# A change to a kernel

A Trainium2 kernel in raw Bass. Each change is traced through the code before it is run; then its result is given, and at the end why.

## The inputs

From the reference program:

~~~python
kernel_name = 'mk_adj_preln_d4_adj_r2_5cfa3b'
~~~

The reference program's inputs, by name, type and shape:

~~~text
x: float32 [8, 1024, 128]
adj: int32 [8, 1024, 1024]
L0_gnn_W: float32 [256, 128]
L0_gnn_b: float32 [128]
L1_gnn_W: float32 [128, 128]
L1_gnn_a: float32 [256, 1]
L2_gnn_W: float32 [128, 128]
L2_gnn_a: float32 [256, 1]
L3_gnn_Wq: float32 [128, 128]
L3_gnn_bq: float32 [128]
L3_gnn_Wk: float32 [128, 128]
L3_gnn_bk: float32 [128]
L3_gnn_Wv: float32 [128, 128]
L3_gnn_bv: float32 [128]
L3_gnn_Wo: float32 [128, 128]
L3_gnn_bo: float32 [128]
~~~

## The kernel

This version passes the check below. Parts that the changes do not touch are left out, as marked.

~~~python
import concourse.bass as bass
from concourse import mybir
# ... lines 3 to 8 stand in the diff
ACT = mybir.ActivationFunctionType
AX = mybir.AxisListType.X
B, N, C = 8, 1024, 128
P = 128
T = N // P
# ... lines 14 to 20 stand in the diff
HUGE = 3e38
ALPHA = (0.0, 0.2)
TERMS = ((0, 0), (0, 1), (0, 2), (1, 0), (1, 1), (2, 0))
KQ = D * len(TERMS)
# ... lines 25 to 31 stand in the diff
LN_STEPS = 5 + 3 * NEWTON + 1
def apart(eng):
    eng.nop(nofuse=True)
class Count:
    def __init__(self, sem, per):
        self.sem, self.per = sem, per
    def of(self, g, n):
        return g * self.per + n
    def before(self, g, n):
        return g * self.per + (n - self.per)
def not_first(g):
    return not isinstance(g, int) or g > 0
class Chain:
    def __init__(self, count, g, n=0):
        self.sem, self.count, self.g, self.n = count.sem, count, g, n
    def next(self):
        self.n += 1
        assert self.n <= self.count.per
        return self.count.of(self.g, self.n)
def build(nc, x, adj, W0, b0, W1, a1, W2, a2, Wq, bq, Wk, bk, Wv, bv, Wo, bo, out):
    ctx = ExitStack()
    with ctx:
        def sb(name, shape, dt=F32):
            return ctx.enter_context(nc.sbuf_tensor(name, shape, dt))
        def sem(name):
            return ctx.enter_context(nc.semaphore(name))
        def count(name, per):
            return Count(sem(name), per)
        ident = sb("ident", [P, P])
# ... lines 61 to 67 stand in the diff
        wadd = [sb("wadd1", [P, C + 2]), sb("wadd2", [P, C + 2])]
# ... lines 69 to 76 left out
        xA = sb("xA", [P, T, C])
# ... lines 78 to 84 stand in the diff
        agg = sb("agg", [P, 2, C])
# ... lines 86 to 88 left out
        outT = sb("outT", [P, 2, N])
        xn = outT[:, 0, :].rearrange("p (t c) -> p t c", t=T)
# ... lines 91 to 97 stand in the diff
        erow = sb("erow", [1, N])
# ... lines 99 to 103 left out
        c3row = sb("c3row", [3, N], BF16)
# ... lines 105 to 108 left out
        stackq = U1[:, 0:H * N // 2].bitcast(BF16).rearrange("p (h n) -> p h n", h=H)
        stackk = U1[:, H * N // 2:H * N].bitcast(BF16).rearrange("p (h n) -> p h n", h=H)
# ... lines 111 to 118 left out
        qk = U2[:, 0:2 * N].rearrange("p (b n) -> p b n", b=2)
        qkr = U2[:, 2 * N:4 * N].rearrange("p (b n) -> p b n", b=2)
        PT3 = U2[:, :].rearrange("p (b h n) -> p b h n", b=2, h=GH)
        att = U2[:, 0:N]
# ... lines 123 to 129 stand in the diff
        rdh = sb("rdh", [P, 2, T, GH])
        ps = ctx.enter_context(nc.psum_tensor("ps", [P, 8, HALF], F32))
        hscr = nc.dram_tensor("hscr", (N + 1, C), F32).ap()
        def banks(b):
            return ps[:, b:b + 2, :].rearrange("p b n -> p (b n)")
        def bankb(b):
            return ps[:, b, :].bitcast(BF16)
        ABANK = 7
        OUTB = 4
        MXB = 5
# ... lines 140 to 142 left out
        s_setdve = sem("s_setdve")
        s_setact = sem("s_setact")
        s_zero = sem("s_zero")
        s_ready = sem("s_ready")
        x_loaded = count("x_loaded", 16)
        adjk_loaded = [count("adjk0", 16 * T // 2), count("adjk1", 16 * T // 2)]
        keys_made = count("keys_made", T)
# ... lines 150 to 156 left out
        rows_used = count("rows_used", T)
# ... lines 158 to 168 stand in the diff
        hT_full = count("hT_full", 3)
# ... lines 170 to 186 left out
        pv_full = count("pv_full", 2 * len(ADD_TILES))
# ... lines 188 to 195 left out
        qk_act = count("qk_act", 6)
        qk_dve = count("qk_dve", 4)
        stacked = [count(f"stacked{h}", 16 * STACK_DMAS) for h in range(H)]
# ... lines 199 to 205 stand in the diff
        p_ready = count("p_ready", 2 * 2 * T * 2)
        pv3_done = count("pv3_done", 2 * 2 * T)
        out_evac = count("out_evac", 2 * 2)
# ... lines 209 to 214 left out
        xo_ready = count("xo_ready", 1)
# ... lines 216 to 226 stand in the diff
            col = lambda v: v.rearrange("(n a) -> n a", a=1)
# ... lines 228 to 254 left out
            def load_stacks(g):
                for h in range(H):
                    for side, stack in ((0, stackq), (1, stackk)):
                        if h == 0 and side == 0:
                            sp.wait_ge(pv_full.sem, pv_full.of(g, 2 * len(ADD_TILES)))
                            sp.wait_ge(qk_act.sem, qk_act.of(g, 6))
                            sp.wait_ge(qk_dve.sem, qk_dve.of(g, 4))
# ... lines 262 to 267 stand in the diff
                        sp.wait_ge(mb_made.sem, mb_made.of(g, t - 1))
                    elif not_first(g):
                        sp.wait_ge(mb_made.sem, mb_made.before(g, T - 1 + t))
                    sp.dma_start(adjm[:, t % 2, :], adj[g, t * P:(t + 1) * P, :]).then_inc(adjm_loaded[t % 2].sem, 16)
# ... lines 272 to 286 stand in the diff
            graphs(sp, both, first, last)
        @block.gpsimd
# ... lines 289 to 295 stand in the diff
            pool.wait_ge(s_zero, 16)
            def gather(g):
                for t in range(T):
# ... lines 299 to 303 left out
                    elif not_first(g):
                        pool.wait_ge(rows_used.sem, rows_used.before(g, T - 1 + t))
                    apart(pool)
                    for k in range(S):
                        pool.indirect_dma_start(
# ... lines 309 to 326 stand in the diff
            dve.wait_ge(s_setdve, 3)
            dve.wait_ge(s_setpe, 1)
            V.tensor_copy(wT[:, :, :], ps[:, 0, :].rearrange("p (t n) -> p t n", t=4))
            V.tensor_copy(wtmp[:, :, :], ps[:, 1, 0:2 * P].rearrange("p (t n) -> p t n", t=2)).then_inc(s_setdve, 1)
# ... lines 331 to 372 left out
            def norm_A(g):
                dve.wait_ge(x_loaded.sem, x_loaded.of(g, 16))
                if not_first(g):
                    dve.wait_ge(h_stored.sem, h_stored.before(g, 16))
                if not_first(g):
                    dve.wait_ge(hTA_full.sem, hTA_full.before(g, 2))
                ch = Chain(ch_lnA, g)
# ... lines 380 to 406 stand in the diff
                if t >= 2:
                    dve.wait_ge(aggT_full.sem, aggT_full.of(g, t - 1))
                else:
                    if not_first(g):
# ... lines 411 to 413 left out
            def finish_rows(g, t):
                dve.wait_ge(l0_full.sem, l0_full.of(g, t + 1))
                V.scalar_tensor_tensor(out=xA[:, t, :], in0=ps[:, ABANK, P:2 * P], scalar=0.0, in1=x0[:, t, :],
                                       op0=ALU.max, op1=ALU.add).then_inc(abank_dve.sem, 1)
            def reduce_step(g, t):
# ... lines 419 to 426 stand in the diff
                    dve.wait_ge(erow_full.sem, erow_full.before(g, 1))
                V.tensor_scalar(ecol[:, :], vals[:, :, 0], 0.0, None, ALU.is_equal).then_inc(ch.sem, 1)
                dve.wait_ge(ch.sem, ch.next())
                V.tensor_scalar(nancol[:, :], ecol[:, :], HUGE, HUGE, ALU.mult, ALU.mult).then_inc(ch.sem, 1)
                dve.wait_ge(ch.sem, ch.next())
# ... lines 432 to 438 stand in the diff
                    dve.wait_ge(abank_dve.sem, abank_dve.of(g, T))
                    if not_first(g):
                        dve.wait_ge(hT_full.sem, hT_full.before(g, 3))
                else:
                    dve.wait_ge(x_ready.sem, x_ready.of(g, l))
                    dve.wait_ge(hT_full.sem, hT_full.of(g, l))
                layernorm(ch, xA if l == 0 else xB, xn, lnB).then_inc(ch.sem, 1)
                dve.wait_ge(ch.sem, ch.next())
            def add_cols(g, l):
                dve.wait_ge(proj_act.sem, proj_act.of(g, l + 1))
                ch = Chain(ch_c, g, CH_C * l)
                V.tensor_scalar(dcs[:, 0, :], haug[:, :, C], 1.0 - ALPHA[l], None, ALU.mult)
                V.tensor_scalar(dcs[:, 1, :], haug[:, :, C], ALPHA[l], None, ALU.mult).then_inc(ch.sem, 1)
                dve.wait_ge(ch.sem, ch.next())
            def add_max(g, l):
# ... lines 454 to 482 left out
            def add_logits(g, l):
                dve.wait_ge(ns_ready.sem, ns_ready.of(g, l + 1))
                for jt in range(T):
                    n = l * T + jt
                    dve.wait_ge(bias_full.sem, bias_full.of(g, n + 1))
                    if n >= 2:
                        dve.wait_ge(pt_ready.sem, pt_ready.of(g, n - 1))
                    V.scalar_tensor_tensor(out=Z[:, jt % 2, :], in0=NS, scalar=dcs[:, 0, jt:jt + 1],
                                           in1=banks(2 * (jt % 2)), op0=ALU.max, op1=ALU.add).then_inc(z_ready.sem, 1)
            def add_out(g, l):
# ... lines 493 to 522 left out
            def qkv(g):
# ... lines 524 to 529 left out
                dve.wait_ge(qk_act.sem, qk_act.of(g, 2))
                V.tensor_tensor(qkr[:, 0, :], qk[:, 0, :], parts[:, 0, 0, :], ALU.subtract).then_inc(qk_dve.sem, 1)
                dve.wait_ge(qk_act.sem, qk_act.of(g, 4))
                V.tensor_tensor(qkr[:, 1, :], qk[:, 1, :], parts[:, 1, 0, :], ALU.subtract).then_inc(qk_dve.sem, 1)
# ... lines 534 to 543 stand in the diff
                        for n in range(2):
# ... lines 545 to 548 left out
                            apart(dve)
                            V.tensor_tensor_reduce(
# ... lines 551 to 556 stand in the diff
                V.tensor_tensor(neg, mxp[:, 0, :, :], mxp[:, 1, :, :], ALU.max).then_inc(ch.sem, 1)
                dve.wait_ge(ch.sem, ch.next())
                V.tensor_scalar(m3[:, :, :, 0], neg, -1.0, None, ALU.mult).then_inc(ch.sem, 1)
                dve.wait_ge(ch.sem, ch.next())
# ... lines 561 to 576 left out
            def last_residual(g):
# ... lines 578 to 581 left out
                last.then_inc(xo_ready.sem, 1)
            def stage_B(g, a):
                def beside(what, *args):
                    if a is not None:
# ... lines 586 to 614 stand in the diff
            def first(g):
                norm_A(g)
                for t in range(T):
# ... lines 618 to 625 stand in the diff
            act.wait_ge(s_setdve, 6)
            def evac_hA(g):
                for n in range(2):
                    act.wait_ge(hTA_full.sem, hTA_full.of(g, n + 1))
                    if n == 0:
                        if not_first(g):
                            act.wait_ge(l0_full.sem, l0_full.before(g, T))
                    A.activation(hTA[:, n * HALF:(n + 1) * HALF], ps[:, ABANK, :], ACT.Copy).then_inc(abank_act.sem, 1)
            def evac_agg(g, t):
                act.wait_ge(aggT_full.sem, aggT_full.of(g, t + 1))
# ... lines 636 to 653 stand in the diff
            def add_evac(g, l):
                act.wait_ge(proj_full.sem, proj_full.of(g, l + 1))
                for n, (t0, t1) in enumerate(ADD_TILES):
                    m = t1 - t0
                    last = A.activation(haug[:, t0:t1, 0:C + 2], ps[:, 2 + n, 0:m * (C + 2)].rearrange(
                        "p (t c) -> p t c", t=m), ACT.Copy)
                last.then_inc(proj_act.sem, 1)
                act.wait_ge(ns_full.sem, ns_full.of(g, l + 1))
                if l == 0:
                    if not_first(g):
                        act.wait_ge(o_stored.sem, o_stored.before(g, 16))
                A.activation(NS, banks(0), ACT.Copy).then_inc(ns_ready.sem, 1)
            def add_exp(g, l):
                for jt in range(T):
                    n = l * T + jt
                    act.wait_ge(z_ready.sem, z_ready.of(g, n + 1))
                    kw = dict(bias=dcs[:, 1, jt:jt + 1]) if l else {}
                    A.activation(PT[:, jt, :], Z[:, jt % 2, :], ACT.Exp, **kw).then_inc(pt_ready.sem, 1)
                act.wait_ge(cs_full.sem, cs_full.of(g, l + 1))
                A.activation(colsum[:, :], ps[0:1, 3, 0:AW], ACT.Copy).then_inc(cs_ready.sem, 1)
                if l == 0:
                    act.wait_ge(ym_ready.sem, ym_ready.of(g, 1))
                    A.activation(ye, ym, ACT.Exp).then_inc(ye_ready.sem, 1)
            def qk_evac(g):
# ... lines 678 to 686 left out
                for n in range(2):
                    act.wait_ge(qk_dve.sem, qk_dve.of(g, n + 1))
                    A.activation(parts[:, n, 1, :], qkr[:, n, :], ACT.Copy).then_inc(qk_act.sem, 1)
            def max_rows(g, grp):
                act.wait_ge(m3_full.sem, m3_full.of(g, grp + 1))
# ... lines 692 to 740 stand in the diff
            pe.wait_ge(s_wload, 16 * LOADS)
            pe.wait_ge(s_setdve, 3)
            for n in range(4):
                pe.transpose(ps[:, 0, n * P:(n + 1) * P], wnat[:, n, :], ident[:, :])
# ... lines 745 to 752 left out
            def trans_hA(g):
                pe.wait_ge(hA_ready.sem, hA_ready.of(g, 1))
                for n in range(2):
                    if n == 0:
                        if not_first(g):
                            pe.wait_ge(abank_dve.sem, abank_dve.before(g, T))
                    else:
                        pe.wait_ge(abank_act.sem, abank_act.of(g, 1))
# ... lines 761 to 799 stand in the diff
                    pe.wait_ge(z_ready.sem, z_ready.of(g, 2 * T))
                for t in range(T):
                    last = pe.transpose(ps[:, t // 4, (t % 4) * P:(t % 4 + 1) * P], xn[:, t, :], ident[:, :])
                last.then_inc(hT_full.sem, 1)
            def add_proj(g, l):
# ... lines 805 to 808 left out
                for n, (t0, t1) in enumerate(ADD_TILES):
                    for t in range(t0, t1):
                        o = ps[:, 2 + n, (t - t0) * (C + 2):(t - t0 + 1) * (C + 2)]
                        last = M(o, hT[:, t * P:(t + 1) * P], wadd[l][:, :], start=True, stop=True)
                last.then_inc(proj_full.sem, 1)
# ... lines 814 to 823 stand in the diff
                last.then_inc(c3_full.sem, 1)
# ... lines 825 to 827 left out
                for jt in range(T):
                    if jt >= 2:
# ... lines 830 to 837 stand in the diff
                for jt in range(T):
                    last = M(ps[0:1, 3, 0:AW], ones[:, 0:1], haug[:, jt, :], start=(jt == 0), stop=(jt == T - 1))
# ... lines 840 to 863 left out
            def scores_max(g, h, t):
# ... lines 865 to 870 left out
                for n in range(2):
                    u = (h * T + t) * 2 + n
                    if u >= 2:
                        pe.wait_ge(mx_used.sem, mx_used.of(g, u - 1))
# ... lines 875 to 919 stand in the diff
                    if grp == 0:
                        pe.wait_ge(p_ready.sem, p_ready.of(g, 2 * 2 * T * 2))
                    for t in range(T):
                        last = pe.transpose(ps[:, 2 * grp + t // 4, (t % 4) * P:(t % 4 + 1) * P],
# ... lines 924 to 932 left out
                for t in range(T):
                    o = ps[:, t // 4, (t % 4) * P:(t % 4 + 1) * P]
# ... lines 935 to 975 stand in the diff
# ... lines 976 to 980 left out
    for name in _INS:
        a = np.ascontiguousarray(inputs[name])
        arrays[f"in_{name}"] = a
        args.append(nc.dram_tensor(f"in_{name}", a.shape, mybir.dt.from_np(a.dtype), kind="ExternalInput").ap())
    args.append(nc.dram_tensor("out_x", (B, N, C), F32, kind="ExternalOutput").ap())
    build(nc, *args)
    return run_bass_kernel_spmd(nc, [arrays], core_ids=[0]).results[0]["out_x"]
~~~

## The check

Each version is built for the chip and then run in the instruction-level simulator with its race detector on. The run must end, and the outputs must be finite and agree with the reference within bounds. A version can fail by a data race, a semaphore race, a deadlock, NaN or inf, wrong values, a read of memory that it has not written, or a refusal by the build. The simulator fills memory that was never written with NaN and refuses most reads of bytes that still belong to an earlier tile. The race detector takes semaphore waits and drains, with what follows from them, as order. Queue order serves between TensorE's matmuls and transposes, except in the row-tile case below; on another engine it does not order a compute instruction's write after an earlier compute instruction's read, whatever the distance. It also counts as data races, when nothing orders them, two engines on one PSUM bank and 32-partition quadrant, reads included; two matmuls from different row tiles of one tiling mode into one bank and quadrant; and two Pool instructions in which different Q7 cores both read or both write the same 16 partitions, the cores being counted from each operand's start partition. A wait on an engine's compute instruction covers its earlier compute instructions. Most reads of SBUF or PSUM bytes last written under another tensor's name are refused, padding included.

## Change 1, to the kernel above

~~~diff
--- before.py
+++ after.py
@@ -3,6 +3,7 @@
 from contextlib import ExitStack
 F32 = mybir.dt.float32
 BF16 = mybir.dt.bfloat16
+FP8 = mybir.dt.float8e4
 I32 = mybir.dt.int32
 U32 = mybir.dt.uint32
 ALU = mybir.AluOpType
@@ -14,7 +15,11 @@
 HALF = N // 2
 S = 25
 ROUNDS = (S + 7) // 8
+WB = 4
+NW = N // WB
+TK = 4 + 6 + 2 * (2 * ROUNDS - 1)
 H, D = 8, C // 8
+VW = D + 1
 GH = 4
 EPS = 1e-5
 BIG = 2.0 ** 100
@@ -25,7 +30,8 @@
 KS = KQ + 3
 AW = C + 3
 ADD_TILES = ((0, 3), (3, 6), (6, 8))
-STACK_DMAS = 2 * len(TERMS)
+STACK_DMAS = 2 * len(TERMS) + 1
+LATE = 10
 NEWTON = 3
 LOADS = 16
 CH_C = 1 + 6
@@ -61,7 +67,10 @@
         identb = sb("identb", [P, P], BF16)
         ones = sb("ones", [P, P])
         onesb = sb("onesb", [P, P], BF16)
-        revj = sb("revj", [P, N])
+        wbase = sb("wbase", [P, NW])
+        wbit = sb("wbit", [P, 2, WB], I32)
+        identbig = sb("identbig", [P, P], BF16)
+        ones3 = sb("ones3", [3, N], BF16)
         zrow = sb("zrow", [1, C])
         w0 = sb("w0", [P, 2, C])
         b0r = sb("b0r", [1, C])
@@ -78,7 +87,12 @@
         hA = sb("hA", [P, T, C])
         hTA = sb("hTA", [P, N])
         adjk = sb("adjk", [P, 2, N], I32)
-        key = sb("key", [P, N])
+        word = sb("word", [P, NW])
+        key = sb("key", [P, NW])
+        wtop = sb("wtop", [P, 8 * ROUNDS])
+        wint = sb("wint", [P, 2, 8 * ROUNDS], I32)
+        bits = sb("bits", [P, 2, 8 * ROUNDS * WB], I32)
+        key2 = sb("key2", [P, 8 * ROUNDS * WB])
         vals = sb("vals", [P, T, 8 * ROUNDS])
         idx = sb("idx", [P, T, S], U32)
         rows = sb("rows", [P, 2, S * C])
@@ -91,7 +105,7 @@
         hT = outT[:, 1, :]
         adjm = sb("adjm", [P, 2, N], I32)
         mb = sb("mb", [P, T, N], BF16)
-        mbT = sb("mbT", [P, T, N], BF16)
+        mT = sb("mT", [P, 2, T, N], FP8)
         junk = sb("junk", [P, 2, N], BF16)
         ecol = sb("ecol", [P, T])
         nancol = sb("nancol", [P, T])
@@ -123,7 +137,7 @@
         attT = U2[:, N:2 * N]
         xo = U2[:, 2 * N:3 * N].rearrange("p (t c) -> p t c", t=T)
         parts = sb("parts", [P, 2, 3, N], BF16)
-        vaug = sb("vaug", [P, T, H, 32])
+        vaug = sb("vaug", [P, T, H, VW])
         mxp = sb("mxp", [P, 2, GH, T])
         mneg = sb("mneg", [P, 3, GH, T])
         m3 = sb("m3", [P, GH, T, 4], BF16)
@@ -158,11 +172,11 @@
         aggT_full = count("aggT_full", T)
         l0_full = count("l0_full", T)
         ch_lnA = count("ch_lnA", LN_STEPS)
-        ch_tk = count("ch_tk", T * (2 * ROUNDS - 1))
+        ch_tk = count("ch_tk", T * TK)
         adjm_loaded = [count("adjm0", 16 * T // 2), count("adjm1", 16 * T // 2)]
         mb_made = count("mb_made", T)
-        mbT_full = count("mbT_full", T)
-        mbT_made = count("mbT_made", T)
+        mT_full = count("mT_full", T)
+        mT_made = count("mT_made", T)
         erow_full = count("erow_full", 1)
         erow_ready = count("erow_ready", 1)
         ch_mb = count("ch_mb", 3)
@@ -199,7 +213,7 @@
         mx_full = count("mx_full", H * 2 * T)
         mx_used = count("mx_used", H * 2 * T)
         ch_m = count("ch_m", 2 * 4)
-        m_ready = count("m_ready", 3)
+        m_ready = count("m_ready", 2)
         m3_full = count("m3_full", 2)
         m3_ready = count("m3_ready", H)
         st_full = count("st_full", 2 * 2 * T * 2)
@@ -216,11 +230,12 @@
         o_stored = count("o_stored", 16)
         block = ctx.enter_context(nc.Block())
         def graphs(eng, both, first, last):
-            first(0)
-            both(0)
-            with eng.Fori(1, B - 1) as g:
-                both(g)
-            last(B - 1)
+            first(0, 0)
+            both(0, 0)
+            with eng.Fori(1, B - 2, 2) as g:
+                both(g, 1)
+                both(g + 1, 0)
+            last(B - 1, (B - 1) % 2)
         @block.sync
         def _(sp):
             row = lambda v: v.rearrange("(a n) -> a n", a=1)
@@ -262,6 +277,7 @@
                         for n, term in enumerate(TERMS):
                             sp.dma_start(stack[n * D:(n + 1) * D, h, :],
                                          parts[h * D:(h + 1) * D, side, term[side], :]).then_inc(stacked[h].sem, 16)
+                    sp.dma_start(stackk[KQ:KS, h, :], ones3[:, :]).then_inc(stacked[h].sem, 16)
             def load_M(g):
                 for t in range(T):
                     if t >= 2:
@@ -272,15 +288,15 @@
             def store(g):
                 sp.wait_ge(xo_ready.sem, xo_ready.of(g, 1))
                 sp.dma_start(out[g, :, :].rearrange("(t p) c -> p t c", p=P), xo).then_inc(o_stored.sem, 16)
-            def first(g):
+            def first(g, par):
                 load_A(g)
                 load_M(g)
-            def both(g):
+            def both(g, par):
                 load_A(g + 1)
                 load_stacks(g)
+                load_M(g + 1)
                 store(g)
-                load_M(g + 1)
-            def last(g):
+            def last(g, par):
                 load_stacks(g)
                 store(g)
                 sp.wait_ge(o_stored.sem, 16 * B)
@@ -289,7 +305,7 @@
         def _(pool):
             pool.memset(ident[:, :], 0.0).then_inc(s_ready, 1)
             pool.memset(zrow[:, :], 0.0).then_inc(s_const, 1)
-            pool.iota(revj[:, :].bitcast(I32), pattern=[[-1, N]], base=N, channel_multiplier=0).then_inc(s_ready, 1)
+            pool.iota(wbase[:, :].bitcast(I32), pattern=[[-2 ** WB, NW]], base=2 ** WB * NW, channel_multiplier=0).then_inc(s_ready, 1)
             pool.wait_ge(s_ready, 2)
             pool.affine_select(out=ident[:, :], in_=ident[:, :], compare_op=ALU.not_equal, fill=1.0,
                                base=0, pattern=[[-1, P]], channel_multiplier=1).then_inc(s_ready, 1)
@@ -309,18 +325,24 @@
                             out=rows[:, t % 2, k * C:(k + 1) * C], out_offset=None, in_=hscr[:, :],
                             in_offset=bass.IndirectOffsetOnAxis(ap=idx[:, t, k:k + 1], axis=0),
                         ).then_inc(gathered[t % 2].sem, 16)
-            graphs(pool, lambda g: gather(g + 1), gather, lambda g: None)
+            graphs(pool, lambda g, par: gather(g + 1), lambda g, par: gather(g), lambda g, par: None)
         @block.vector
         def _(dve):
             V = dve
             V.memset(ones[:, :], 1.0)
             V.memset(haug[:, :, :], 1.0)
             V.memset(vaug[:, :, :, :], 1.0)
+            V.memset(ones3[:, :], 1.0)
+            V.memset(ps[:, OUTB, :], 0.0)
+            for b in range(WB):
+                V.memset(wbit[:, 0, b:b + 1], WB - 1 - b)
+                V.memset(wbit[:, 1, b:b + 1], b)
             V.memset(onesb[:, :], 1.0).then_inc(s_setdve, 1)
             dve.wait_ge(s_setdve, 1)
             dve.wait_ge(s_ready, 3)
             V.tensor_copy(identb[:, :], ident[:, :])
-            V.tensor_copy(revj[:, :], revj[:, :].bitcast(I32)).then_inc(s_setdve, 1)
+            V.tensor_scalar(identbig[:, :], ident[:, :], BIG, None, ALU.mult)
+            V.tensor_copy(wbase[:, :], wbase[:, :].bitcast(I32)).then_inc(s_setdve, 1)
             dve.wait_ge(s_setdve, 2)
             dve.wait_ge(s_wload, 16 * LOADS)
             V.tensor_scalar(bqk[:, 0:1], bqk[:, 0:1], 0.25, None, ALU.mult).then_inc(s_setdve, 1)
@@ -380,27 +402,53 @@
                 layernorm(ch, x0, hA, lnA).then_inc(ch.sem, 1)
                 dve.wait_ge(ch.sem, ch.next())
                 V.tensor_scalar(hA[:, :, :], hA[:, :, :], 0.0, None, ALU.max).then_inc(hA_ready.sem, 1)
+            def eight_by_eight(ch, top, keys):
+                for r in range(ROUNDS):
+                    V.max(top[:, 8 * r:8 * r + 8], keys).then_inc(ch.sem, 1)
+                    dve.wait_ge(ch.sem, ch.next())
+                    apart(dve)
+                    if r < ROUNDS - 1:
+                        V.match_replace(keys, top[:, 8 * r:8 * r + 8], keys, 0.0).then_inc(ch.sem, 1)
+                        dve.wait_ge(ch.sem, ch.next())
+                        apart(dve)
             def topk(g, t):
                 dve.wait_ge(adjk_loaded[t % 2].sem, adjk_loaded[t % 2].of(g, 16 * (t // 2 + 1)))
-                ch = Chain(ch_tk, g, t * (2 * ROUNDS - 1))
-                ins = V.scalar_tensor_tensor(out=key[:, :], in0=adjk[:, t % 2, :], scalar=0.0, in1=revj[:, :],
-                                             op0=ALU.not_equal, op1=ALU.mult)
-                ins.then_inc(keys_made.sem, 1)
+                ch = Chain(ch_tk, g, t * TK)
+                a = adjk[:, t % 2, :].rearrange("p (w b) -> p w b", b=WB)
+                V.scalar_tensor_tensor(out=word[:, :], in0=a[:, :, 0], scalar=2.0, in1=a[:, :, 1],
+                                       op0=ALU.mult, op1=ALU.add).then_inc(ch.sem, 1)
+                dve.wait_ge(ch.sem, ch.next())
+                V.scalar_tensor_tensor(out=word[:, :], in0=word[:, :], scalar=2.0, in1=a[:, :, 2],
+                                       op0=ALU.mult, op1=ALU.add).then_inc(ch.sem, 1)
+                dve.wait_ge(ch.sem, ch.next())
+                V.scalar_tensor_tensor(out=word[:, :], in0=word[:, :], scalar=2.0, in1=a[:, :, 3],
+                                       op0=ALU.mult, op1=ALU.add).then_inc(keys_made.sem, 1)
                 dve.wait_ge(keys_made.sem, keys_made.of(g, t + 1))
+                V.scalar_tensor_tensor(out=key[:, :], in0=word[:, :], scalar=0.0, in1=wbase[:, :],
+                                       op0=ALU.is_gt, op1=ALU.mult).then_inc(ch.sem, 1)
+                dve.wait_ge(ch.sem, ch.next())
+                V.tensor_tensor(key[:, :], key[:, :], word[:, :], ALU.add).then_inc(ch.sem, 1)
+                dve.wait_ge(ch.sem, ch.next())
                 apart(dve)
-                for r in range(ROUNDS):
-                    v8 = vals[:, t, 8 * r:8 * r + 8]
-                    last = V.max(v8, key[:, :])
-                    if r == ROUNDS - 1:
-                        last.then_inc(ch.sem, 1)
-                        dve.wait_ge(ch.sem, ch.next())
-                    else:
-                        last.then_inc(ch.sem, 1)
-                        dve.wait_ge(ch.sem, ch.next())
-                        apart(dve)
-                        V.match_replace(key[:, :], v8, key[:, :], 0.0).then_inc(ch.sem, 1)
-                        dve.wait_ge(ch.sem, ch.next())
-                        apart(dve)
+                eight_by_eight(ch, wtop, key[:, :])
+                V.tensor_copy(wint[:, 0, :], wtop[:, :]).then_inc(ch.sem, 1)
+                dve.wait_ge(ch.sem, ch.next())
+                V.tensor_scalar(wint[:, 1, :], wint[:, 0, :], 2, ~3, ALU.logical_shift_right,
+                                ALU.bitwise_and).then_inc(ch.sem, 1)
+                dve.wait_ge(ch.sem, ch.next())
+                spread = lambda v: v.rearrange("p (w a) -> p w a", a=1).broadcast_to([P, 8 * ROUNDS, WB])
+                along = lambda v: v.rearrange("p (a b) -> p a b", a=1).broadcast_to([P, 8 * ROUNDS, WB])
+                bit, place = (bits[:, n, :].rearrange("p (w b) -> p w b", b=WB) for n in range(2))
+                V.tensor_tensor(bit, spread(wint[:, 0, :]), along(wbit[:, 0, :]), ALU.logical_shift_right).then_inc(ch.sem, 1)
+                dve.wait_ge(ch.sem, ch.next())
+                V.tensor_scalar(bit, bit, 1, None, ALU.bitwise_and).then_inc(ch.sem, 1)
+                dve.wait_ge(ch.sem, ch.next())
+                V.tensor_tensor(place, spread(wint[:, 1, :]), along(wbit[:, 1, :]), ALU.subtract).then_inc(ch.sem, 1)
+                dve.wait_ge(ch.sem, ch.next())
+                V.tensor_tensor(key2[:, :].rearrange("p (w b) -> p w b", b=WB), bit, place, ALU.mult).then_inc(ch.sem, 1)
+                dve.wait_ge(ch.sem, ch.next())
+                apart(dve)
+                eight_by_eight(ch, vals[:, t, :], key2[:, :])
                 V.tensor_scalar(idx[:, t, :], vals[:, t, 0:S], -1.0, float(N), ALU.mult, ALU.add).then_inc(idx_ready.sem, 1)
             def reduce_rows(g, t):
                 dve.wait_ge(gathered[t % 2].sem, gathered[t % 2].of(g, 16 * S * (t // 2 + 1)))
@@ -419,8 +467,6 @@
                 reduce_rows(g, t)
                 if t >= 1:
                     finish_rows(g, t - 1)
-                if t == T - 1:
-                    finish_rows(g, t)
             def empties(g):
                 ch = Chain(ch_mb, g)
                 if not_first(g):
@@ -432,7 +478,7 @@
                 V.tensor_scalar(nancol[:, :], nancol[:, :], 0.0, None, ALU.mult).then_inc(ch.sem, 1)
                 dve.wait_ge(ch.sem, ch.next())
                 dve.wait_ge(erow_full.sem, erow_full.of(g, 1))
-                V.tensor_copy(erow[:, :], banks(0)[0:1, :]).then_inc(erow_ready.sem, 1)
+                V.tensor_copy(erow[:, :], banks(MXB)[0:1, :]).then_inc(erow_ready.sem, 1)
             def norm_B(g, l):
                 ch = Chain(ch_lnB, g, l * LN_STEPS)
                 if l == 0:
@@ -534,10 +580,7 @@
                 for n in range(2):
                     dve.wait_ge(qk_act.sem, qk_act.of(g, 5 + n))
                     V.tensor_tensor(parts[:, n, 2, :], qkr[:, n, :], parts[:, n, 1, :], ALU.subtract).then_inc(qk_dve.sem, 1)
-            def set_ones(g):
-                dve.wait_ge(pv_full.sem, pv_full.of(g, 2 * len(ADD_TILES)))
-                V.memset(stackk[KQ:KS, :, :], 1.0).then_inc(m_ready.sem, 1)
-            def head_max(g, grp):
+            def head_max(g, grp, after_head):
                 for hh in range(GH):
                     h = grp * GH + hh
                     for t in range(T):
@@ -551,6 +594,7 @@
                                 out=junk[:, 0, n * HALF:(n + 1) * HALF], in0=ps[:, MXB + n, :],
                                 in1=mb[:, t, n * HALF:(n + 1) * HALF], scale=1.0, scalar=-HUGE, op0=ALU.add,
                                 op1=ALU.max, accum_out=mxp[:, n, hh, t:t + 1]).then_inc(mx_used.sem, 1)
+                    after_head(hh)
                 ch = Chain(ch_m, g, 4 * grp)
                 neg, r = mneg[:, 0, :, :], mneg[:, 1, :, :]
                 dve.wait_ge(mx_used.sem, mx_used.of(g, (grp + 1) * GH * T * 2))
@@ -586,29 +630,34 @@
                         what(a, *args)
                 beside(norm_A)
                 beside(topk, 0)
-                for l in range(2):
-                    norm_B(g, l)
-                    beside(topk, 1 + 3 * l)
-                    add_cols(g, l)
-                    add_max(g, l)
-                    beside(topk, 2 + 3 * l)
-                    add_logits(g, l)
-                    if l == 1:
-                        beside(reduce_step, 1)
-                    beside(topk, 3 + 3 * l)
-                    add_out(g, l)
-                    if l == 0:
-                        beside(reduce_step, 0)
+                norm_B(g, 0)
+                beside(topk, 1)
+                add_cols(g, 0)
+                add_max(g, 0)
+                beside(topk, 2)
+                add_logits(g, 0)
+                beside(topk, 3)
+                beside(reduce_step, 0)
+                add_out(g, 0)
+                norm_B(g, 1)
+                beside(reduce_step, 1)
+                beside(topk, 4)
+                add_cols(g, 1)
+                add_max(g, 1)
+                beside(topk, 5)
+                beside(reduce_step, 2)
+                add_logits(g, 1)
+                beside(topk, 6)
+                beside(reduce_step, 3)
+                add_out(g, 1)
                 norm_B(g, 2)
-                set_ones(g)
                 qkv(g)
                 beside(topk, 7)
-                beside(reduce_step, 2)
-                head_max(g, 0)
-                beside(reduce_step, 3)
-                head_max(g, 1)
-                for t in range(4, T):
-                    beside(reduce_step, t)
+                beside(reduce_step, 4)
+                head_max(g, 0, lambda hh: beside(reduce_step, 5) if hh == 1 else None)
+                beside(reduce_step, 6)
+                head_max(g, 1, lambda hh: beside(reduce_step, 7) if hh == 1 else None)
+                beside(finish_rows, 7)
                 normalise(g)
                 last_residual(g)
                 beside(empties)
@@ -618,8 +667,9 @@
                     topk(g, t)
                 for t in range(T):
                     reduce_step(g, t)
+                finish_rows(g, T - 1)
                 empties(g)
-            graphs(dve, lambda g: stage_B(g, g + 1), first, lambda g: stage_B(g, None))
+            graphs(dve, lambda g, par: stage_B(g, g + 1), lambda g, par: first(g), lambda g, par: stage_B(g, None))
         @block.scalar
         def _(act):
             A = act
@@ -636,18 +686,18 @@
                 if t >= 1:
                     act.wait_ge(l0_full.sem, l0_full.of(g, t))
                 A.activation(aggT[:, :], ps[:, ABANK, 0:P], ACT.Copy).then_inc(abank_act.sem, 1)
-            def masks(g):
-                if not_first(g):
+            def mask(g, t):
+                if t == 0 and not_first(g):
                     act.wait_ge(mx_used.sem, mx_used.before(g, H * 2 * T))
-                for t in range(T):
-                    act.wait_ge(adjm_loaded[t % 2].sem, adjm_loaded[t % 2].of(g, 16 * (t // 2 + 1)))
-                    if t == 0:
-                        if not_first(g):
-                            act.wait_ge(mbT_full.sem, mbT_full.before(g, T))
-                    A.activation(mb[:, t, :], adjm[:, t % 2, :], ACT.Copy, bias=-BIG, scale=BIG).then_inc(mb_made.sem, 1)
-                for jt in range(T):
-                    act.wait_ge(mbT_full.sem, mbT_full.of(g, jt + 1))
-                    A.activation(mbT[:, jt, :], bankb(jt % 4), ACT.Copy).then_inc(mbT_made.sem, 1)
+                act.wait_ge(adjm_loaded[t % 2].sem, adjm_loaded[t % 2].of(g, 16 * (t // 2 + 1)))
+                if t == 0 and not_first(g):
+                    act.wait_ge(mT_full.sem, mT_full.before(g, T))
+                A.activation(mb[:, t, :], adjm[:, t % 2, :], ACT.Copy, bias=-BIG, scale=BIG).then_inc(mb_made.sem, 1)
+            def mask_T(g, par, jt):
+                act.wait_ge(mT_full.sem, mT_full.of(g, jt + 1))
+                apart(act)
+                A.activation(mT[:, par, jt, :], bankb(MXB + jt % 2), ACT.Copy, scale=1.0 / BIG,
+                             saturate=False).then_inc(mT_made.sem, 1)
             def relu_T(g, l):
                 act.wait_ge(hT_full.sem, hT_full.of(g, l + 1))
                 A.activation(hT[:, :], banks(0), ACT.Relu).then_inc(hT_ready.sem, 1)
@@ -692,49 +742,65 @@
                 for hh in range(GH):
                     A.activation(stackq[KQ:KS, grp * GH + hh, :], bankb(MXB)[32 * hh:32 * hh + 3, :],
                                  ACT.Copy).then_inc(m3_ready.sem, 1)
-            def exps(g, grp):
-                for ih in range(2):
-                    for jt in range(T):
-                        n = (grp * 2 + ih) * T + jt
-                        for pair in range(2):
-                            act.wait_ge(st_full.sem, st_full.of(g, 2 * n + pair + 1))
-                            if n >= 2 and pair == 0:
-                                act.wait_ge(pv3_done.sem, pv3_done.of(g, n - 1))
-                            A.activation(PT3[:, n % 2, 2 * pair:2 * pair + 2, :], ps[:, 2 * pair:2 * pair + 2, :],
-                                         ACT.Exp).then_inc(p_ready.sem, 1)
+            def exps(g, grp, beside_step):
+                def out_copy(ih):
                     act.wait_ge(pv3_done.sem, pv3_done.of(g, (grp * 2 + ih + 1) * T))
                     A.activation(outT[:, grp, ih * HALF:(ih + 1) * HALF], ps[:, OUTB, :], ACT.Copy).then_inc(out_evac.sem, 1)
+                for k in range(2 * T):
+                    n = grp * 2 * T + k
+                    for pair in range(2):
+                        act.wait_ge(st_full.sem, st_full.of(g, 2 * n + pair + 1))
+                        if n >= 2 and pair == 0:
+                            act.wait_ge(pv3_done.sem, pv3_done.of(g, n - 1))
+                        A.activation(PT3[:, n % 2, 2 * pair:2 * pair + 2, :], ps[:, 2 * pair:2 * pair + 2, :],
+                                     ACT.Exp).then_inc(p_ready.sem, 1)
+                        if k == T and pair == 0:
+                            out_copy(0)
+                    beside_step(k)
+                out_copy(1)
             def att_evac(g):
                 act.wait_ge(attT_full.sem, attT_full.of(g, 1))
                 A.activation(attT, banks(MXB), ACT.Copy).then_inc(attT_ready.sem, 1)
-            def stage_B(g, a):
+            def stage_B(g, a, par):
                 def beside(what, *args):
                     if a is not None:
                         what(a, *args)
                 beside(evac_hA)
-                for l in range(2):
-                    relu_T(g, l)
-                    add_evac(g, l)
-                    add_exp(g, l)
-                    beside(evac_agg, l)
+                relu_T(g, 0)
+                add_evac(g, 0)
+                add_exp(g, 0)
+                beside(evac_agg, 0)
+                relu_T(g, 1)
+                add_evac(g, 1)
+                beside(evac_agg, 1)
+                add_exp(g, 1)
+                beside(evac_agg, 2)
                 relu_T(g, 2)
+                beside(evac_agg, 3)
                 qk_evac(g)
-                beside(evac_agg, 2)
+                beside(evac_agg, 4)
+                beside(evac_agg, 5)
                 max_rows(g, 0)
-                beside(evac_agg, 3)
-                exps(g, 0)
+                beside(evac_agg, 6)
+                exps(g, 0, lambda k: beside(evac_agg, 7) if k == LATE else None)
                 max_rows(g, 1)
-                exps(g, 1)
-                for t in range(4, T):
-                    beside(evac_agg, t)
+                def masks(k):
+                    if k < T:
+                        beside(mask, k)
+                    else:
+                        beside(mask_T, 1 - par, k - T)
+                exps(g, 1, masks)
                 att_evac(g)
-                beside(masks)
             def first(g):
                 evac_hA(g)
                 for t in range(T):
                     evac_agg(g, t)
-                masks(g)
-            graphs(act, lambda g: stage_B(g, g + 1), first, lambda g: stage_B(g, None))
+                for t in range(T):
+                    mask(g, t)
+                for t in range(T):
+                    mask_T(g, 0, t)
+            graphs(act, lambda g, par: stage_B(g, g + 1, par), lambda g, par: first(g),
+                   lambda g, par: stage_B(g, None, par))
         @block.tensor
         def _(pe):
             M = pe.matmul
@@ -761,39 +827,42 @@
                     for t in range(4 * n, 4 * n + 4):
                         last = pe.transpose(ps[:, ABANK, (t % 4) * P:(t % 4 + 1) * P], hA[:, t, :], ident[:, :])
                     last.then_inc(hTA_full.sem, 1)
-            def agg_tile(g, t):
+            def agg_T(g, t):
                 pe.wait_ge(rows_used.sem, rows_used.of(g, t + 1))
                 if t == 0:
                     pe.wait_ge(abank_act.sem, abank_act.of(g, 2))
                 else:
                     pe.wait_ge(abank_dve.sem, abank_dve.of(g, t))
                 pe.transpose(ps[:, ABANK, 0:P], agg[:, t % 2, :], ident[:, :]).then_inc(aggT_full.sem, 1)
+            def agg_out(g, t):
                 pe.wait_ge(abank_act.sem, abank_act.of(g, 3 + t))
                 o = ps[:, ABANK, P:2 * P]
                 M(o, hTA[:, t * P:(t + 1) * P], w0[:, 0, :], start=True, stop=False)
                 M(o, aggT[:, :], w0[:, 1, :], start=False, stop=False)
                 M(o, ones[0:1, :], b0r[:, :], start=False, stop=True).then_inc(l0_full.sem, 1)
-            def masks_T(g):
+            def agg_tile(g, t):
+                agg_T(g, t)
+                agg_out(g, t)
+            def erow_T(g):
                 pe.wait_ge(ch_mb.sem, ch_mb.of(g, 1))
-                if not_first(g):
-                    pe.wait_ge(xo_ready.sem, xo_ready.before(g, 1))
-                for t in range(T):
-                    last = M(ps[0:1, t // 4, (t % 4) * P:(t % 4 + 1) * P], ecol[:, t:t + 1], ident[:, :],
+                for t in range(T):
+                    last = M(ps[0:1, MXB + t // 4, (t % 4) * P:(t % 4 + 1) * P], ecol[:, t:t + 1], ident[:, :],
                              start=True, stop=True)
                 last.then_inc(erow_full.sem, 1)
-                pe.wait_ge(mb_made.sem, mb_made.of(g, T))
-                pe.wait_ge(erow_ready.sem, erow_ready.of(g, 1))
-                for jt in range(T):
-                    if jt >= 4:
-                        pe.wait_ge(mbT_made.sem, mbT_made.of(g, jt - 3))
-                    for t in range(T):
-                        last = pe.transpose(bankb(jt % 4)[:, t * P:(t + 1) * P], mb[:, t, jt * P:(jt + 1) * P],
-                                            identb[:, :])
-                    last.then_inc(mbT_full.sem, 1)
+            def mask_T(g, jt):
+                if jt == 0:
+                    pe.wait_ge(mb_made.sem, mb_made.of(g, T))
+                if jt >= 2:
+                    pe.wait_ge(mT_made.sem, mT_made.of(g, jt - 1))
+                for t in range(T):
+                    last = pe.transpose(bankb(MXB + jt % 2)[:, t * P:(t + 1) * P], mb[:, t, jt * P:(jt + 1) * P],
+                                        identb[:, :])
+                last.then_inc(mT_full.sem, 1)
             def trans_x(g, l):
                 pe.wait_ge(ch_lnB.sem, ch_lnB.of(g, (l + 1) * LN_STEPS))
                 if l == 0:
-                    pe.wait_ge(mbT_made.sem, mbT_made.of(g, T))
+                    if not_first(g):
+                        pe.wait_ge(xo_ready.sem, xo_ready.before(g, 1))
                 elif l == 1:
                     pe.wait_ge(z_ready.sem, z_ready.of(g, T))
                 else:
@@ -814,10 +883,13 @@
                 for n in range(2):
                     last = M(ps[:, n, :], wsrc[l][:, :], hT[:, n * HALF:(n + 1) * HALF], start=True, stop=True)
                 last.then_inc(ns_full.sem, 1)
+                if l == 0:
+                    pe.wait_ge(erow_ready.sem, erow_ready.of(g, 1))
+                    pe.wait_ge(mT_made.sem, mT_made.of(g, T))
                 for n in range(2):
                     last = M(ps[:, MXB + n, :], wdst[l][:, :], hT[:, n * HALF:(n + 1) * HALF], start=True, stop=True)
                 last.then_inc(d_full.sem, 1)
-            def add_bias(g, l):
+            def add_bias(g, l, par):
                 pe.wait_ge(c_ready.sem, c_ready.of(g, l + 1))
                 for t in range(T):
                     last = pe.transpose(bankb(MXB)[0:3, t * P:(t + 1) * P], c3[:, t, 0:3], identb[:, :])
@@ -830,8 +902,8 @@
                         pe.wait_ge(z_ready.sem, z_ready.of(g, l * T + jt - 1))
                     for n in range(2):
                         o = ps[:, 2 * (jt % 2) + n, :]
-                        M(o, identb[:, :], mbT[:, jt, n * HALF:(n + 1) * HALF], start=True, stop=False)
-                        last = M(o, onesb[0:3, :], c3row[:, n * HALF:(n + 1) * HALF], start=False, stop=True)
+                        M(o, onesb[0:3, :], c3row[:, n * HALF:(n + 1) * HALF], start=True, stop=False)
+                        last = M(o, identbig[:, :], mT[:, par, jt, n * HALF:(n + 1) * HALF], start=False, stop=True)
                     last.then_inc(bias_full.sem, 1)
             def add_pv(g, l):
                 pe.wait_ge(z_ready.sem, z_ready.of(g, (l + 1) * T))
@@ -875,45 +947,46 @@
                     M(ps[:, MXB + n, :], stackq[0:KQ, h, t * P:(t + 1) * P], stackk[0:KQ, h, n * HALF:(n + 1) * HALF],
                       start=True, stop=True).then_inc(mx_full.sem, 1)
             def max_rows(g, grp):
-                pe.wait_ge(m_ready.sem, m_ready.of(g, 2 + grp))
+                pe.wait_ge(m_ready.sem, m_ready.of(g, 1 + grp))
                 for hh in range(GH):
                     for t in range(T):
                         last = pe.transpose(bankb(MXB)[32 * hh:32 * hh + 3, t * P:(t + 1) * P], m3[:, hh, t, 0:3],
                                             identb[:, :])
                 last.then_inc(m3_full.sem, 1)
-            def attend(g, grp, beside_step):
-                def scores(ih, jt):
-                    n = (grp * 2 + ih) * T + jt
-                    for pair in range(2):
-                        if n == 0:
-                            if pair == 0:
-                                pe.wait_ge(qk_act.sem, qk_act.of(g, 3))
-                        else:
-                            pe.wait_ge(p_ready.sem, p_ready.of(g, 2 * (n - 1) + pair + 1))
-                        for k in range(2):
-                            h = grp * GH + 2 * pair + k
-                            o = ps[:, 2 * pair + k, :]
-                            M(o, stackk[0:KS, h, jt * P:(jt + 1) * P], stackq[0:KS, h, ih * HALF:(ih + 1) * HALF],
-                              start=True, stop=False)
-                            last = M(o, identb[:, :], mbT[:, jt, ih * HALF:(ih + 1) * HALF], start=False, stop=True)
-                        last.then_inc(st_full.sem, 1)
+            def attend(g, grp, par, beside_half):
+                def scores(k, pair):
+                    n = grp * 2 * T + k
+                    ih, jt = k // T, k % T
+                    if n > 0:
+                        pe.wait_ge(p_ready.sem, p_ready.of(g, 2 * (n - 1) + pair + 1))
+                    elif pair == 0:
+                        pe.wait_ge(qk_act.sem, qk_act.of(g, 3))
+                    for m in range(2):
+                        h = grp * GH + 2 * pair + m
+                        o = ps[:, 2 * pair + m, :]
+                        M(o, stackk[0:KS, h, jt * P:(jt + 1) * P], stackq[0:KS, h, ih * HALF:(ih + 1) * HALF],
+                          start=True, stop=False)
+                        last = M(o, identbig[:, :], mT[:, par, jt, ih * HALF:(ih + 1) * HALF], start=False, stop=True)
+                    last.then_inc(st_full.sem, 1)
+                def sums(k):
+                    n = grp * 2 * T + k
+                    ih, jt = k // T, k % T
+                    pe.wait_ge(p_ready.sem, p_ready.of(g, 2 * n + 2))
+                    if jt == 0 and n > 0:
+                        pe.wait_ge(out_evac.sem, out_evac.of(g, grp * 2 + ih))
+                    for hh in range(GH):
+                        last = M(ps[32 * hh:32 * hh + VW, OUTB, :], vaug[:, jt, grp * GH + hh, :], PT3[:, n % 2, hh, :],
+                                 start=(jt == 0), stop=(jt == T - 1), tile_position=(0, 32 * hh))
+                    last.then_inc(pv3_done.sem, 1)
                 pe.wait_ge(m3_ready.sem, m3_ready.of(g, (grp + 1) * GH))
-                scores(0, 0)
-                for ih in range(2):
-                    for jt in range(T):
-                        n = (grp * 2 + ih) * T + jt
-                        if (ih, jt) != (1, T - 1):
-                            nxt = ih * T + jt + 1
-                            scores(nxt // T, nxt % T)
-                        beside_step(ih * T + jt)
-                        pe.wait_ge(p_ready.sem, p_ready.of(g, 2 * n + 2))
-                        if jt == 0 and n > 0:
-                            pe.wait_ge(out_evac.sem, out_evac.of(g, grp * 2 + ih))
-                        for hh in range(GH):
-                            h = grp * GH + hh
-                            last = M(ps[32 * hh:32 * hh + 32, OUTB, :], vaug[:, jt, h, :], PT3[:, n % 2, hh, :],
-                                     start=(jt == 0), stop=(jt == T - 1), tile_position=(0, 32 * hh))
-                        last.then_inc(pv3_done.sem, 1)
+                for k in range(2 * T):
+                    scores(k, 0)
+                    beside_half(2 * k)
+                    if k > 0:
+                        sums(k - 1)
+                    scores(k, 1)
+                    beside_half(2 * k + 1)
+                sums(2 * T - 1)
             def project(g):
                 for grp in range(2):
                     pe.wait_ge(out_evac.sem, out_evac.of(g, 2 * grp + 2))
@@ -935,41 +1008,55 @@
                     M(o, attT[:, t * P:(t + 1) * P], wT[:, 3, :], start=True, stop=False)
                     last = M(o, ones[0:1, :], bor[:, :], start=False, stop=True)
                 last.then_inc(y3_full.sem, 1)
-            def stage_B(g, a):
+            def stage_B(g, a, par):
                 def beside(what, *args):
                     if a is not None:
                         what(a, *args)
                 beside(trans_hA)
-                for l in range(2):
-                    trans_x(g, l)
-                    add_proj(g, l)
-                    add_bias(g, l)
-                    add_pv(g, l)
-                    beside(agg_tile, l)
+                trans_x(g, 0)
+                add_proj(g, 0)
+                add_bias(g, 0, par)
+                add_pv(g, 0)
+                beside(agg_tile, 0)
+                trans_x(g, 1)
+                add_proj(g, 1)
+                beside(agg_tile, 1)
+                add_bias(g, 1, par)
+                beside(agg_tile, 2)
+                add_pv(g, 1)
                 trans_x(g, 2)
+                beside(agg_tile, 3)
                 qkv(g)
-                beside(agg_tile, 2)
+                beside(agg_tile, 4)
                 for h in range(GH):
                     for t in range(T):
                         scores_max(g, h, t)
+                beside(agg_tile, 5)
                 max_rows(g, 0)
-                beside(agg_tile, 3)
-                def next_max(n):
-                    for t in range(2):
-                        scores_max(g, GH + n // 4, 2 * (n % 4) + t)
-                attend(g, 0, next_max)
+                beside(agg_tile, 6)
+                def next_max(half):
+                    scores_max(g, GH + half // T, half % T)
+                    if half == 2 * LATE + 1:
+                        beside(agg_T, 7)
+                    if half == 2 * LATE + 3:
+                        beside(agg_out, 7)
+                attend(g, 0, par, next_max)
                 max_rows(g, 1)
-                attend(g, 1, lambda n: None)
-                for t in range(4, T):
-                    beside(agg_tile, t)
+                def next_mask(half):
+                    if half >= 2 * T and half % 2:
+                        beside(mask_T, half // 2 - T)
+                attend(g, 1, par, next_mask)
                 project(g)
-                beside(masks_T)
+                beside(erow_T)
             def first(g):
                 trans_hA(g)
                 for t in range(T):
                     agg_tile(g, t)
-                masks_T(g)
-            graphs(pe, lambda g: stage_B(g, g + 1), first, lambda g: stage_B(g, None))
+                for t in range(T):
+                    mask_T(g, t)
+                erow_T(g)
+            graphs(pe, lambda g, par: stage_B(g, g + 1, par), lambda g, par: first(g),
+                   lambda g, par: stage_B(g, None, par))
 _INS = ['x', 'adj', 'L0_gnn_W', 'L0_gnn_b', 'L1_gnn_W', 'L1_gnn_a', 'L2_gnn_W', 'L2_gnn_a', 'L3_gnn_Wq', 'L3_gnn_bq',
         'L3_gnn_Wk', 'L3_gnn_bk', 'L3_gnn_Wv', 'L3_gnn_bv', 'L3_gnn_Wo', 'L3_gnn_bo']
 def kernel(**inputs):
~~~

### Trace

1. The diff, hunk by hunk.
- Constants: FP8, WB=4, NW=256, TK, VW=17, STACK_DMAS=13, LATE=10.
- SBUF: revj, the old key and mbT go. wbase, wbit, identbig, ones3, word, a smaller key, wtop, wint, bits, key2 and mT [P,2,T,N] FP8 come. vaug shrinks to VW.
- Counts: ch_tk has T*TK, mT_full and mT_made replace mbT_full and mbT_made, m_ready has 2.
- graphs: Fori step 2 with a parity.
- SP: a ones DMA per head; load_M moves before store.
- Pool: the iota now makes wbase.
- DVE: setup memsets (OUTB bank 4 included), a two-level topk, erow read from banks 5 and 6, set_ones removed, reduce steps re-placed.
- ACT: mask and mask_T split, exps interleaved, evac_agg re-placed.
- PE: agg_tile split, masks_T split into erow_T and mask_T, add_bias and attend use identbig and mT, new interleaving, `first` reordered.

2. Do the graphs cover 0 to 7? Passing code ran Fori(1, 7) and then last(7), so the end is exclusive. `eng.Fori(1, B - 2, 2)` gives g = 1, 3, 5, and the body covers g and g+1, so 1 to 6. Parities are 0 for graph 0, 1 for g odd, 0 for g+1, and 1 for last(7). Graph g reads mT[par], and mask_T in stage g writes mT[1-par] for g+1. The halves alternate correctly.

3. Does topk's chain fit TK? ROUNDS=4, so each eight_by_eight takes 7 increments, and TK = 4+6+14 = 24. Increments: two on word, two on key, 7, one on the wint copy, one on the shift, four on bit and place, 7. The total is 24. keys_made rises once per tile as before. The count is exact.

4. Are the topk values right? wbase[w] = 4096-16w = 16(256-w). A nonzero word gives key = 16(256-w)+word, below 2^24. wint1 = (key>>2)&~3 = 4(256-w) = N-4w, and place = N-4w-b = N-j. The bit comes from a shift by 3-b, matching a[:,:,0] having weight 8. Thirty-two nonzero words hold at least 25 neighbours if there are that many. Empty slots give 0 and idx = N, the zero row. In each eight_by_eight every match_replace is waited for. The values hold.

5. Do partitions 17 to 31 of each quadrant in OUTB get read unwritten? out_copy reads `ps[:, OUTB, :]` on all 128 partitions, while the sums write `ps[32 * hh:32 * hh + VW, ...]`. `V.memset(ps[:, OUTB, :], 0.0)` writes the whole bank before s_setdve reaches 1, and PE starts after s_setdve 3. add_proj later puts finite values there. The bytes are written.

6. Who writes stackk[KQ:KS] now? SP copies `ones3` into it, 13 DMAs per head and side pair, matching STACK_DMAS. load_stacks still waits pv_full for all tiles before the first, which covered the deleted memset. ones3 is written in DVE setup, long before. m_ready falls to 2 and PE waits of(g, 1+grp). Consistent.

7. Is the new mask operand sound? mb is 0 or -BIG; scaled by 1/BIG it gives 0 or -1, exact in FP8. identbig is BIG on the diagonal, a power of two exact in bf16. PE reads it after DVE's s_setdve 2 stage. SBUF shrinks overall: mbT's 16 KiB becomes mT's 16 KiB, revj and key lose about 6 KiB net. Mixed bf16 by FP8 matmul: the Trainium skill does not say it is refused.

8. Banks 0 and 1: the old masks_T waited on xo_ready. `trans_x` at l=0 now waits `xo_ready.before(g, 1)` = g, which is graph g-1's residual. Closed.

9. Banks 5 and 6 in the steady stage. PE's mask_T(g+1, jt) uses `bankb(MXB + jt % 2)` and waits mT_made.of(jt-1) from jt=2, so copy jt-2 is done. The first two follow max_rows(g,1), whose evacuation precedes m3_ready, waited by attend. After jt=7, `project` waits out_evac.of(g, 4), incremented by out_copy(1). ACT issues this after beside_step(15), the copy of jt=7, so that wait covers both last copies. erow_T comes after project, which passes attT_ready before its last product. So here the copies of jt=6 and jt=7 are ordered before the erow matmuls.

10. The same banks in `first(0)`. PE runs mask_T(0,0) to mask_T(0,7), then `erow_T(g)` directly, with no project in between.
- mask_T(0,6): waits mT_made >= 5, transposes into bank 5, mT_full becomes 7.
- mask_T(0,7): waits mT_made >= 6 (copies 0 to 5 done), transposes into bank 6, mT_full becomes 8.
- erow_T(0): its only wait is `pe.wait_ge(ch_mb.sem, ch_mb.of(g, 1))`, value 1. Then t=0..3 write `ps[0:1, 5, ...]` and t=4..7 write `ps[0:1, 6, ...]`.
- ACT: copy 6 waits mT_full >= 7 and reads bank 5; copy 7 waits mT_full >= 8 and reads bank 6, both on all partitions.

11. Could ch_mb carry the order? Its first increment is DVE's `V.tensor_scalar(ecol...)` in empties, after finish_rows(0,7), which waits l0_full 8. That needs PE's agg_tile(0,7) and ACT's evac_agg(0,7), both ahead of the masks on their queues. No DVE wait in `first` is on mT_made or on anything ACT increments after mask_T. So mT_made >= 8 is not implied. The wait `mT_made.of(g, T)` stands only in add_proj, later. The deleted masks_T had erow first, in banks 0 and 1, with erow_ready before the transposes.

12. Effect: copy 7 can only start once the jt=7 transposes complete, just when PE goes on to the erow matmuls. PE writes partition 0 of banks 5 and 6, quadrant 0, while ACT's reads of them are unordered. The Trainium skill's PSUM page calls two engines on one bank and quadrant at once a collision, and semaphores are the only guard. The erow write also overwrites row 0 of the transposed mask.

13. The remaining places: agg_T(7) at half 21 and agg_out at 23 pair with ACT's evac_agg at k=10. ACT's out_copy(0) sits after pair 0 at k=8, and PE reaches sums(7) before scores(8,1), so no cycle. DVE's reduce_step(7) falls after head 1 of the second group, before half 21. These close.

14. Weighing: the two-level topk, the parity and the OUTB rows hold. The erow matmuls in first(0) against ACT's copies 6 and 7 have no ordering on any schedule, and this comes in the first graph, before any output. A race report on PSUM bank 5 or 6 is the forecast.

Verdict before the run: it fails with a data race (chance of passing: 4 in 100).

### Result

The version failed with a data race.

~~~text
PsumBankConflict: PSUM bank conflict (core 0): Activation READ(ps) and the earlier PE WRITE(ps) both use PSUM bank 5, partitions 0-31, and nothing orders them: the earlier instruction is PE instruction #116 and engine Activation is only synchronized with PE instructions through #104.
Prior Instruction I-13400 :  PE Matmult out=[dt.float32@ps_set+2944:[[4096, 1], [1, 128]]] in=[dt.float32@ident_set:[[128, 128], [1, 128]], dt.float32@ecol_set+3:[[8, 128], [1, 1]]] start_tensor_calc=True stop_tensor_calc=True tile_size=(128, 32) tile_position=(0, 0) 
Current Instruction I-11465 : ACT Activation out=[dt.float8e4@mT_set+6144:[[16384, 128], [1, 1024]]] in=[dt.bfloat16@ps_set+5120:[[8192, 128], [1, 1024]], 0, 0.0000000000000000000000000000007888609052210118, 0] func=ActivationFunctionType.Copy  update:S[mT_made]++1
~~~

## Trying a fix

Step 10 found the race: PE #116 is erow's t=3 matmul, Activation's read the jt=6 copy (`mT_set+6144`), both bank 5. Step 13 missed a cycle: in `stage_B`, `agg_tile` 2 awaits `evac_agg` 2, queued behind `add_exp`'s `cs_full` wait, which PE likely satisfies in the later `add_pv`.

~~~diff
--- before.py
+++ after.py
@@ -714,5 +714,5 @@
                         act.wait_ge(o_stored.sem, o_stored.before(g, 16))
                 A.activation(NS, banks(0), ACT.Copy).then_inc(ns_ready.sem, 1)
-            def add_exp(g, l):
+            def add_exp(g, l, before_sums=lambda: None):
                 for jt in range(T):
                     n = l * T + jt
@@ -720,4 +720,5 @@
                     kw = dict(bias=dcs[:, 1, jt:jt + 1]) if l else {}
                     A.activation(PT[:, jt, :], Z[:, jt % 2, :], ACT.Exp, **kw).then_inc(pt_ready.sem, 1)
+                before_sums()
                 act.wait_ge(cs_full.sem, cs_full.of(g, l + 1))
                 A.activation(colsum[:, :], ps[0:1, 3, 0:AW], ACT.Copy).then_inc(cs_ready.sem, 1)
@@ -774,6 +775,5 @@
                 add_evac(g, 1)
                 beside(evac_agg, 1)
-                add_exp(g, 1)
-                beside(evac_agg, 2)
+                add_exp(g, 1, lambda: beside(evac_agg, 2))
                 relu_T(g, 2)
                 beside(evac_agg, 3)
@@ -845,4 +845,5 @@
                 agg_out(g, t)
             def erow_T(g):
+                pe.wait_ge(mT_made.sem, mT_made.of(g, T))
                 pe.wait_ge(ch_mb.sem, ch_mb.of(g, 1))
                 for t in range(T):
~~~

Waiting for all eight `mT_made` increments orders both last copies before the erow matmuls. ACT makes those copies without erow, so no new cycle arises. With `evac_agg` 2 ahead of the `cs_full` wait, PE can finish `agg_out` 2 and reach `add_pv`; the evacuation needs only `agg_T` 2 and earlier products. No count changes. The main risk is another fault in stages the first run never reached. Chance of passing: 77 in 100.

The patched version passed the check.

The run shows that the patched version passes; it was not run on a chip. The added `mT_made` wait cures the race and gives up the overlap of the erow matmuls with the last mask copies in `first`. The `add_exp` hunks were not tested alone, so the cycle, which rests on a left-out `cs_full` increment, is not proven. The same `mT_made` wait in `add_proj` is now redundant: `erow_ready` implies it.

## Why change 1 failed

The rule comes from the check and the PSUM page of the Trainium skill: two engines must not be unordered on one bank and quadrant. Before the change, the erow products stood in banks 0 and 1 ahead of the transposes, which waited for `erow_ready`.

A run on a chip can go wrong: the page measures `PSUM_COLLISION` and wrong reads for overlapping TensorE writes and ScalarE reads, and the erow products can overwrite row 0 of a transposed mask before it is copied.

For the likely second fault the rule is that each engine's queue runs in order, so a wait must not depend on work queued behind another wait that it holds up. Before the change, PE ran `add_pv` ahead of `agg_tile` in each layer, in step with `add_exp` ahead of `evac_agg` on ACT.

The trace in hindsight. The forecast of a data race was right. Steps 10 and 11 decided it, with both banks and the missing `mT_made` wait. Step 9 rightly kept the steady stage apart: `out_evac.of(g, 4)` follows both last copies. The counts of steps 3 and 10 recount correctly, 24 increments and `mT_made` at 5 and 6. Step 13 took up "The remaining places" but did not test `agg_tile` 2 before `add_pv`, so the likely circular wait in `stage_B` went unseen; the patched version does not have it. The passing run settles the doubt of step 7 about the bf16 by FP8 matmul for the build and simulator only.

To carry over. When a change moves products into PSUM banks that another engine is still evacuating, check on every path, the first graph's as well as the steady stage's, that a wait orders the evacuation before the products. Where a PE step that waits for an ACT copy moves ahead of other PE work, check whether ACT needs that work before it reaches the copy.
